# A change to a kernel

A Trainium2 kernel in Tile. Each change is traced through the code before it is run; then its result is given, and at the end why.

## The inputs

From the reference program:

~~~python
kernel_name = 'mk_prb_d2_jaxref_r4_85ad11'
~~~

The reference program's inputs, by name, type and shape:

~~~text
L0_attn_encodings: float32 [8, 1024, 256]
L0_attn_attn_W: float32 [256, 768]
L0_attn_attn_b: float32 [768]
L0_attn_out_W: float32 [256, 256]
L0_attn_out_b: float32 [256]
L0_ffn_router_w: float32 [256, 8]
L0_ffn_router_b: float32 [8]
L0_ffn_expert_w: float32 [8, 256, 256]
L0_ffn_expert_b: float32 [8, 256]
L1_attn_W1: float32 [512, 256]
L1_attn_b1: float32 [512]
L1_attn_W2: float32 [256, 512]
L1_attn_b2: float32 [256]
L1_attn_Wq: float32 [256, 256]
L1_attn_Wk: float32 [256, 256]
L1_attn_Wv: float32 [256, 256]
L1_attn_Wo: float32 [256, 256]
L1_ffn_W_exp: float32 [256, 1024]
L1_ffn_b_exp: float32 [1024]
L1_ffn_up_weights: float32 [10, 512, 2, 2]
L1_ffn_up_bias: float32 [1024]
L1_ffn_down_weights: float32 [10, 512, 2, 2]
L1_ffn_W_con: float32 [1024, 256]
L1_ffn_b_con: float32 [256]
L1_ffn_down_bias: float32 [256]
~~~

## The kernel

This version passes the check below. Parts that the changes do not touch are left out, as marked.

~~~python
import itertools
from collections import deque
from contextlib import ExitStack
import concourse.bass as bass
import concourse.tile as tile
from concourse import mybir
from concourse._compat import with_exitstack
F32 = mybir.dt.float32
F32R = mybir.dt.float32r
BF16 = mybir.dt.bfloat16
I32 = mybir.dt.int32
AF = mybir.ActivationFunctionType
# ... lines 13 to 17 left out
NTOK = 1024
D = 256
P = 128
NT = NTOK // P
NTT = NB * NT
NH = 16
NE = 8
NX = NTT + NE - 1
DH = 1024
NST = 10
LN_EPS = 1e-5
EPS = 1e-6
# ... lines 30 to 36 stand in the diff
EARLY = (1, 2)
GO = 64
PARTS = 3
IDLE = 1
DEFER = (2, 2)
# ... lines 42 to 48 left out
C_ID, C_NEG, C_TRI, C_TRU, C_CLAMP, C_CNT, C_DESC, C_ETA, C_P, C_IOTA, C_END = (
    0, 128, 256, 385, 513, 521, 649, 657, 659, 660, 660 + NX,
)
def chunks(src):
    return src.rearrange("(c p) f -> p c f", p=P)
@with_exitstack
def two_layers(ctx: ExitStack, tc: tile.TileContext, a: dict, out: bass.AP):
    nc = tc.nc
    PE, DVE, ACT, POOL, SP = nc.tensor, nc.vector, nc.scalar, nc.gpsimd, nc.sync
    const = ctx.enter_context(tc.tile_pool(name="const", bufs=1, reuse_waits="tile"))
    small = ctx.enter_context(tc.tile_pool(name="small", bufs=2, reuse_waits="tile"))
    dram = ctx.enter_context(tc.tile_pool(name="dram", bufs=1, space=DRAM))
    def load(pool, name, shape, src):
        t = pool.tile(shape, F32, tag=name, name=name)
        SP.dma_start(t, src)
        return t
    cst = load(const, "cst", [P, C_END], a["consts"])
# ... lines 66 to 72 stand in the diff
    iota = cst[:, C_IOTA : C_IOTA + NX]
    identb = const.tile([P, P], BF16, tag="identb", name="identb")
    DVE.tensor_copy(identb, ident)
    negmask = const.tile([P, 512], F32, tag="negmask", name="negmask")
    POOL.memset(negmask[:, : 512 - P], 0.0)
    POOL.tensor_copy(negmask[:, 512 - P :], cst[:, C_NEG : C_NEG + P])
    ones = const.tile([P, P], F32, tag="ones", name="ones")
    POOL.memset(ones, 1.0)
    half = const.tile([P, NT], F32, tag="half", name="half")
    POOL.memset(half, 0.5)
    nhalf = const.tile([P, NT], F32, tag="nhalf", name="nhalf")
    POOL.memset(nhalf, -0.5)
    masked = const.tile([P, 1], F32, tag="masked", name="masked")
    POOL.memset(masked, MASKED)
# ... lines 87 to 89 left out
    where = const.tile([P, NX], I32, tag="where", name="where")
    stack0 = [const.tile([P, 4, NTOK], BF16, tag=f"{k}0", name=f"{k}0") for k in "qk"]
    psum = ctx.enter_context(tc.tile_pool(name="psum", bufs=1, space=PSUM))
    roles, turns = {}, {}
    def assign(**to):
        for role, banks in to.items():
            roles[role], turns[role] = banks, itertools.cycle(banks)
    def bank(name, role="ms", shape=(P, 512), dt=F32):
        return psum.tile(list(shape), dt, tag=f"bank{next(turns[role])}", name=name)
    def any_bank(name):
        return bank(name, "any")
    def wide():
        assign(mx=(0, 1, 2), sc=(3, 4, 5), av=(6,), ms=(7,), any=(0, 3, 7, 4, 1, 6, 5, 2))
    def spill(name, shape, dt=F32):
        return [dram.tile(shape, dt, tag=f"{name}{b}", name=f"{name}{b}") for b in range(NB)]
# ... lines 105 to 113 stand in the diff
    y2_d = spill("y2", [P, NT, D])
    sorted_d = dram.tile([NX * P, D], F32, tag="sorted", name="sorted")
    mixed_d = dram.tile([NX * P, D], F32, tag="mixed", name="mixed")
    ew_d = dram.tile([NE * P, 4 * D], F32, tag="ew", name="ew")
    we_d = dram.tile([P, 2, 2 * DH], F32, tag="we", name="we")
    wc_d = dram.tile([2, DH, D], F32, tag="wc", name="wc")
    def split(src, hi, lo):
        ACT.copy(hi, src)
        DVE.tensor_tensor(lo, src, hi.bitcast(F32), ALU.subtract)
    def pair(pool, shape, tag, name, bufs=None):
        kw = {} if bufs is None else {"bufs": bufs}
        return tuple(
            pool.tile(shape, F32R, tag=tag + s, name=name + s, **kw) for s in ("_h", "_l")
        )
    def weight(pool, stage, name, shape, src):
        if stage is None:
            with tc.tile_pool(name=f"st_{name}", bufs=2, reuse_waits="tile") as p:
                stage = lambda n, name: p.tile([P, n], F32, tag="stage", name=name)
                return weight(pool, stage, name, shape, src)
        hi, lo = pair(pool, shape, name, name)
        for i, s in enumerate(src):
            n = 1
            for k in shape[2:]:
                n *= k
            t = stage(n, f"{name}_{i}")
            SP.dma_start(t[: shape[0]], s)
            split(t[: shape[0]], hi[:, i], lo[:, i])
        return hi, lo
    def stacked(pool, name, rows, k):
        m, n = sum(r.shape[0] for r in rows), rows[0].shape[-1]
# ... lines 144 to 146 left out
        to = 0
        for r in rows:
# ... lines 149 to 162 left out
    def two_rows(pool, name, rows):
        k = len(rows)
        out = stacked(pool, name, [r.unsqueeze(0) for r in (*rows, *rows)], k)
        one = pool.tile([2 * k, P], F32R, tag=name + "o", name=name + "o")
        DVE.tensor_copy(one, ones[0 : 2 * k])
        return one, out
    def products(ps, terms, first=None):
# ... lines 170 to 177 left out
    def layernorm(x, xn, n):
# ... lines 179 to 187 left out
        for t in range(nt):
            DVE.tensor_scalar(
                xn[:, t, :], x[:, t, :], mv[:, t, 0:1], rs[:, t : t + 1], ALU.subtract, ALU.mult
            )
    def transposing(src, dst, n):
        for c in range(2):
            ps = any_bank(f"tp_{n}_{c}")
            for i in range(4):
                PE.transpose(ps[:, i * P : (i + 1) * P], src[:, i, c * P : (c + 1) * P], ident)
            split(ps, dst[0][:, c], dst[1][:, c])
# ... lines 198 to 214 left out
    def residue(pool, prt, src, bias, n):
        r = pool.tile([P, 512], F32, tag="res", name=f"res_{n}")
        if bias is None:
            DVE.tensor_tensor(r, src, prt[:, 0], ALU.subtract)
        else:
            DVE.scalar_tensor_tensor(r, src, bias, prt[:, 0], ALU.add, ALU.subtract)
        ACT.copy(prt[:, 1], r)
        POOL.tensor_tensor(prt[:, 2], r, prt[:, 1], ALU.subtract)
    def put(dst, prt):
        SP.dma_start(dst.rearrange("s p f -> p s f"), prt)
# ... lines 225 to 231 stand in the diff
            swap = pool.tile([P, P], F32, tag=f"swap{s}", name=f"swap{s}")
            to = swap.rearrange("p (b e r) -> p b e r", e=2, r=1 << s)
            of = ident.rearrange("p (b e r) -> p b e r", e=2, r=1 << s)
            for i in range(2):
                POOL.tensor_copy(to[:, :, i, :], of[:, :, 1 - i, :])
            swaps.append(swap)
        yield
        def scaled(w, by, n):
            t = small.tile([P, D + 1], F32, tag="bft", name=f"bft_{n}")
# ... lines 241 to 273 stand in the diff
                        yield
                w = new
            return w
        def matrix(name, width):
            w = pool.tile([P, 8, D + 1], F32, tag="bfw", name=f"bfw{name}", bufs=3)
            w = w[:, :, :width]
# ... lines 280 to 286 stand in the diff
            PE.matmul(ps[:, : D + 1], m[:, c], w[:, c], start=True, stop=True)
            ACT.copy(new[:, c], ps[:, : D + 1])
            yield
        w = yield from across(new, coef[:, 0], coef[:, 1], range(7, NST), "u")
        DVE.tensor_tensor(bexp, upb, w[:, :, D], ALU.add)
        for dc in range(2):
            for h in range(2):
                ps = any_bank(f"wx_{dc}_{h}")
                for i in range(4):
                    PE.transpose(
                        ps[:, i * P : (i + 1) * P], w[:, 4 * h + i, dc * P : (dc + 1) * P], ident
                    )
                hi, lo = pair(pool, [P, 512], "we", f"we_{dc}_{h}", bufs=2)
                split(ps, hi, lo)
                at = dc * DH + h * 512
                for k, v in enumerate((hi, lo)):
# ... lines 303 to 310 stand in the diff
            hi, lo = pair(pool, [P, 512], "we", f"wc_{c}", bufs=2)
            split(ps, hi[:, :D], lo[:, :D])
            for k, v in enumerate((hi, lo)):
                SP.dma_start(wc_d[k, c * P : (c + 1) * P], v[:, :D].bitcast(F32))
            yield
    def prepare0(done):
        with ExitStack() as es:
            wp = es.enter_context(tc.tile_pool(name="w0", bufs=1, side="right", reuse_waits="tile"))
            work = es.enter_context(tc.tile_pool(name="wk0", bufs=2, side="right", reuse_waits="tile"))
            def load_x(b, h):
                t = work.tile([P, 4, D], F32, tag="x", name=f"x_{b}_{h}")
                SP.dma_start(
# ... lines 323 to 326 left out
            xs = [load_x(*halves[0])]
            rows = lambda n: [a[n][c * P : (c + 1) * P] for c in range(2)]
            stage = lambda n, name: work.tile([P, n], F32, tag="res", name=name)
            wvr = weight(wp, stage, "wvr0", [P, 2, D + NE], rows("wvr0"))
            bvr = two_rows(wp, "bvr0", [a["bvr0"]])
            bqk = load(wp, "bqk0", [P, 4], a["bqk0"])
            wqk = weight(wp, stage, "wqk0", [P, 2, 512], rows("wqk0"))
            xs.append(load_x(*halves[1]))
            zeros = wp.tile([P, 1, D], F32, tag="zeros", name="zeros")
            POOL.memset(zeros, 0.0)
            vals = [wp.tile([P, NH, 2, 16], F32, tag=f"v{i}", name=f"v0_{i}") for i in range(3)]
# ... lines 338 to 340 left out
            gates9 = wp.tile([P, NT, 3, NE + 1], F32, tag="gates9", name="gates9")
# ... lines 342 to 344 left out
            def choose(b, logits):
                n = f"a{b}"
                shape = [P, NT, NE]
# ... lines 348 to 367 left out
                return SP.dma_start(gates_d[b], gates9.rearrange("p t r e -> p t (r e)"))
            def norm(i):
                b, h = halves[i]
                x = xs[i]
                layernorm(x, x, f"a{b}_{h}")
                SP.dma_start(
                    xn_d[b][h * 512 : (h + 1) * 512].rearrange("(t p) d -> p t d", p=P), x
                )
            def flip(i):
                b, h = halves[i]
                xT = pair(work, [P, 2, 512], "xT", f"xT_a{b}_{h}")
                for _ in transposing(xs[i], xT, f"a{b}_{h}"):
# ... lines 380 to 384 left out
            for i, (b, h) in enumerate(halves):
                n = f"a{b}_{h}"
                xT = xT_next
                if h:
                    logits = small.tile([P, NT, NE], F32, tag="lg", name=f"lg_{n}")
                    after = None
                else:
                    carry = small.tile([P, 2, 1], F32, tag="carry", name=f"carry_{n}")
                    POOL.tensor_copy(carry, after)
                    after = carry
                late = work.tile([P, 2, 4, P + 1], F32, tag="later", name=f"later_{n}", bufs=1)
                for k in range(3, -1, -1):
                    t = 4 * h + k
                    ps = any_bank(f"v_{n}_{t}")
                    products(ps[:, : D + NE], by_token(xT, wvr, k), bvr)
                    v = next(turn)
                    put_values(v, ps)
# ... lines 402 to 409 stand in the diff
                        PE.matmul(
                            to[:, c], plain[:, c * P : (c + 1) * P], tri, start=True, stop=True
                        )
                    if after is None:
                        ACT.copy(late[:, :, k], to)
                    else:
                        for c in range(2):
                            ACT.activation(late[:, c, k], to[:, c], AF.Identity, bias=after[:, c])
                    after = late[:, :, k, P : P + 1]
                    yield
                for c in range(2):
                    to = later_d[b][c][:, h * 512 : (h + 1) * 512]
                    SP.dma_start(to.rearrange("p (k q) -> p k q", q=P), late[:, c, :, :P])
                if i + 1 < len(halves):
                    norm(i + 1)
                for c in range(2):
                    cols = slice(h * 512, (h + 1) * 512)
                    for j in range(2):
                        ps = any_bank(f"qk_{n}_{c}_{j}")
                        project(ps, wqk, j * D + c * P, xT, 0)
                        bias = bqk[:, 2 * j + c : 2 * j + c + 1]
                        prt = work.tile([P, 3, 512], BF16, tag="parts", name=f"prt_{n}_{c}_{j}", bufs=3)
                        ACT.activation(prt[:, 0], ps, AF.Identity, bias=bias)
                        residue(work, prt, ps, bias, f"{n}_{c}_{j}")
                        put(parts_d[0][b][j, c][:, :, cols], prt)
                        yield
                    if c == 0 and i + 1 < len(halves):
                        xT_next = flip(i + 1)
                        if i + 2 < len(halves):
                            xs.append(load_x(*halves[i + 2]))
                        yield
                if h == 0:
                    last = choose(b, logits)
                    done.append(b)
                    first = b * NX // NB
# ... lines 445 to 451 left out
            shape = [P, NTT, NE]
            tile8 = lambda name, bufs=None: small.tile(
                shape, F32, tag=name[:3], name=name, **({"bufs": bufs} if bufs else {})
# ... lines 455 to 465 left out
            at, tot = (work.tile(shape, F32, tag="res", name=n) for n in ("at", "tot"))
# ... lines 467 to 472 left out
            while s < NTT:
                new = work.tile(shape, F32, tag="x", name=f"inc_{s}")
# ... lines 475 to 490 left out
            while s < NE:
                new = small.tile([P, NE], F32, tag="end", name=f"end_{s}", bufs=3)
# ... lines 493 to 498 left out
            DVE.tensor_scalar(start, start, float(P), None, ALU.mult)
            DVE.tensor_tensor(at, at, inc, ALU.add)
            DVE.tensor_tensor(at, at, start.unsqueeze(1).to_broadcast(shape), ALU.add)
            DVE.tensor_tensor(at, at, hot_all, ALU.mult)
            pos = small.tile([P, NTT], F32, tag="pos", name="pos")
            DVE.tensor_reduce(pos, at, AX.X, ALU.add)
            DVE.tensor_copy(place, pos)
            DVE.tensor_tensor(
                there, iota.unsqueeze(1).to_broadcast(shape_x),
                end.unsqueeze(2).to_broadcast(shape_x), ALU.is_ge,
            )
            row = small.tile([P, NX], F32, tag="row", name="row")
            DVE.tensor_reduce(row, there.rearrange("p e x -> p x e"), AX.X, ALU.add)
            DVE.tensor_scalar(row, row, float(NE - 1), float(P), ALU.min, ALU.mult)
            DVE.tensor_tensor(row, row, part.to_broadcast([P, NX]), ALU.add)
            DVE.tensor_copy(where, row)
            yield
    def attention(layer, finish_with, ready=lambda b: None):
        causal = layer == 0
        n = "ab"[layer]
        per = 38 if causal else 64
        due = lambda i: int((i + 1) * PACE[layer]) > int(i * PACE[layer])
        units = [(b, g) for b in range(NB) for g in range(4)]
        sets = [stack0]
# ... lines 523 to 526 left out
        def load_stack(u):
            b, g = units[u]
            ready(b)
            c, gg = g // 2, g % 2
            for i in range(2):
# ... lines 532 to 541 stand in the diff
            diag = causal and k * 512 + w == (t + 1) * P
            for i, j in enumerate(heads):
                PE.matmul(
                    sc[:, i * w : (i + 1) * w],
                    q[0:96, j, t * P : (t + 1) * P], kk[0:96, j, k * 512 : k * 512 + w],
                    start=True, stop=True,
                )
            for i, j in enumerate(heads):
                top = mms[u][:, t, j, k : k + 1]
                s = sc[:, i * w : (i + 1) * w]
                if diag:
                    junk = small.tile([P, 512], BF16, tag="mxj", name=f"mxj_{n}_{u}_{t}_{k}_{j}")
                    DVE.tensor_tensor_reduce(
                        junk[:, :w], s, negmask[:, 512 - w :], 1.0, -3.0e38, ALU.add, ALU.max, top
# ... lines 556 to 558 left out
        def put_max(u):
            mm = mms.pop(u)
            nm = small.tile([P, 4, NT], F32, tag="nm", name=f"nm_{n}_{u}")
            if causal:
                mx = small.tile([P, NT, 4], F32, tag="mxs", name=f"mxs_{n}_{u}")
                DVE.tensor_reduce(mx, mm, AX.X, ALU.max)
                DVE.tensor_tensor(mx, mx, clamp.unsqueeze(2).to_broadcast([P, NT, 4]), ALU.max)
                POOL.tensor_scalar(nm, mx.rearrange("p t j -> p j t"), -1.0, None, ALU.mult)
            else:
                DVE.tensor_reduce(nm.rearrange("p j t -> p t j"), mm, AX.X, ALU.max, negate=True)
            prt = small.tile([P, 3, 4, NT], BF16, tag="nmp", name=f"nmp_{n}_{u}")
            r = small.tile([P, 4, NT], F32, tag="nmr", name=f"nmr_{n}_{u}")
# ... lines 571 to 574 left out
            yield
            ps = bank(f"nmt_{n}_{u}", "put")
            psb = ps[:96, : P // 2].bitcast(BF16)
            PE.transpose(psb, prt.rearrange("p r j t -> p (r j t)"), identb)
            rows = small.tile([96, P], BF16, tag="nmrow", name=f"nmrow_{n}_{u}")
# ... lines 580 to 600 stand in the diff
                mm = small.tile([P, NT, 4, 2], F32, tag="mm", name=f"mm_{n}_{u}")
                mms[u] = mm
                if causal:
                    POOL.memset(mm[:, 0:4, :, 1], -3.0e38)
                steps = []
                for t in range(NT):
                    top = (t + 1) * P if causal else NTOK
                    for k in range(2):
                        w = min(512, top - k * 512)
                        if w > 0:
                            steps += [(t, k, w, heads) for heads in together(w)]
# ... lines 612 to 623 left out
        steps = itertools.count()
        early = (next(steps) for _ in ahead)
        yield early
        with ExitStack() as es:
            wp = es.enter_context(tc.tile_pool(name=f"wa{n}", bufs=1, reuse_waits="tile"))
            work = es.enter_context(tc.tile_pool(name=f"wka{n}", bufs=2, reuse_waits="tile"))
            for i in range(1, NSET):
                sets.append([
                    wp.tile([P, 4, NTOK], BF16, tag=f"{k}{i}", name=f"{k}{i}{n}") for k in "qk"
                ])
                SP.dma_start(sets[i][1][96:99], stack0[1][96:99])
            finish, load_half, extra = finish_with(wp, work)
            later_work = deque()
            values = {}
            def load_values(u):
                b, g = units[u]
                v = work.tile([P, NT, 4, 32], F32, tag="vals", name=f"vals_{n}{u}", bufs=3)
                SP.dma_start(v, vals_d[layer][b][:, :, 4 * g : 4 * g + 4])
                values[u] = v
            def exp_step(u, h, kt, c0, heads):
                q, kk = sets[u % NSET]
                w, m = 512 - c0, len(heads)
                sc = bank(f"sc_{n}_{u}_{h}_{kt}_{heads[0]}", "sc")
                for i, j in enumerate(heads):
                    PE.matmul(
# ... lines 649 to 651 left out
                p = work.tile([P, 512], F32, tag="p", name=f"p_{n}_{u}_{h}_{kt}_{heads[0]}", bufs=11)
                ACT.activation(p[:, : m * w], sc[:, : m * w], AF.Exp, scale=0.25)
                if causal and kt >= 4 * h:
                    to = p[:, : m * w].rearrange("p (i f) -> p i f", i=m)[:, :, :P]
                    POOL.affine_select(
                        to, to, [[0, m], [1, P]], ALU.is_ge, 0.0, base=0, channel_multiplier=-1,
                    )
                return [p[:, i * w : (i + 1) * w] for i in range(m)]
            def weigh(u, av, kt, last, ps4, c0):
                for i in range(4):
                    PE.matmul(
                        av[32 * i : 32 * i + 32, c0:], values[u][:, kt, i], ps4[i],
                        start=(kt == 0), stop=(kt == last),
                    )
            def put_sums(u, h, av):
                b, g = units[u]
# ... lines 668 to 674 stand in the diff
                oT = pair(work, [P, 2, 512], "oT", f"oT_{m}", bufs=1)
                sums, scales = sums_d[layer][h][b], scale_d[layer][h][b]
                folded = lambda s: s.rearrange("j (w f) -> j w f", f=64)
                def compact(name, src):
                    t = small.tile([P, 64], F32, tag=name, name=f"{name}_{m}")
# ... lines 680 to 712 stand in the diff
                    split(v, oT[0][:, c, :], oT[1][:, c, :])
                    yield
                for _ in range(WAIT[layer]):
                    yield IDLE
                yield from finish(b, h, oT, more)
            for u in range(1, NSET - 1):
# ... lines 719 to 725 left out
            pending = deque()
            now = 0
            for u in range(len(units)):
                b, g = units[u]
                if u + NSET - 1 < len(units):
                    load_stack(u + NSET - 1)
                if u + 1 < len(units):
                    load_values(u + 1)
                for h in range(2):
                    last = 4 * h + 3 if causal else NT - 1
                    cell = {}
                    for kt in range(last + 1):
                        c0 = max(0, kt * P - h * 512) if causal else 0
                        ps4 = []
                        for heads in together(512 - c0):
                            ps4 += exp_step(u, h, kt, c0, heads)
                            next(early, None)
                            now += 1
                            idle = True
                            if later_work:
                                idle = next(later_work[0], later_work)
                                if idle is later_work:
                                    later_work.popleft()
                            if idle and due(now):
                                next(extra, None)
                            while pending and pending[0][0] <= now:
                                pending.popleft()[1]()
                        def block(u=u, h=h, kt=kt, last=last, ps4=ps4, c0=c0, cell=cell):
                            if kt == 0:
                                cell["av"] = bank(f"av_{n}_{u}_{h}", "av")
                            weigh(u, cell["av"], kt, last, ps4, c0)
                            if kt == last:
                                put_sums(u, h, cell["av"])
# ... lines 759 to 766 stand in the diff
    def finish0(wp, work, before):
        ready = []
        def load_half(b, h):
            x = work.tile([P, 4, D], F32, tag="x", name=f"xa_{b}_{h}", bufs=1)
            SP.dma_start(x, a["x"][b, h * 512 : (h + 1) * 512].rearrange("(t p) d -> p t d", p=P))
            g = work.tile([P, 4, 3 * (NE + 1)], F32, tag="gates", name=f"gates_{b}_{h}")
            SP.dma_start(g, gates_d[b][:, 4 * h : 4 * h + 4])
            return x, g
        def finish(b, h, oT, loaded):
            outw, b9 = ready
            x, g = loaded
            gT = work.tile([27, 512], F32R, tag="gT", name=f"gT_{b}_{h}", bufs=1)
            ps = bank(f"gt_{b}_{h}")
            for i in range(4):
                PE.transpose(ps[:27, i * P : (i + 1) * P], g[:, i], ident)
            DVE.tensor_copy(gT, ps[:27, :])
            yield
            for i in range(4):
                ps = bank(f"y_{b}_{h}_{i}")
                products(ps[:, :D], by_token(oT, outw, i), (gT[:, i * P : (i + 1) * P], b9))
                DVE.tensor_tensor(x[:, i, :], ps[:, :D], x[:, i, :], ALU.add)
                yield
            SP.dma_start(x1_d[b][:, 4 * h : 4 * h + 4], x)
        def behind():
            yield from itertools.islice(before, 24)
            rows = [a["outw"][c * P : (c + 1) * P] for c in range(2)]
            ready.append(weight(wp, None, "outw", [P, 2, D], rows))
            yield
            ready.append(stacked(wp, "bias9", [a["bias9"]] * 3, 2 * (NE + 1)))
            yield from before
            with ExitStack() as es:
                pool = es.enter_context(tc.tile_pool(name="wx", bufs=1, side="right", reuse_waits="tile"))
                folding = fold(pool)
                for i, _ in enumerate(itertools.chain(spread(pool), experts(pool))):
                    yield
                    if FOLD[0] <= i < FOLD[1] and (i - FOLD[0]) % FOLD[2] == 0:
                        if next(folding, 1) is None:
                            yield
                yield from folding
            es = ExitStack()
            w1 = es.enter_context(tc.tile_pool(name="w1", bufs=1, side="right", reuse_waits="tile"))
            weights.extend((es, weights1(w1)))
# ... lines 809 to 815 stand in the diff
            )
            hi, lo = pair(pool, [P, 512], "we", f"ew_{e}", bufs=2)
            split(t, hi, lo)
            for k, v in enumerate((hi, lo)):
                SP.dma_start(ew_d[e * P : (e + 1) * P, k * 512 : (k + 1) * 512], v.bitcast(F32))
            yield
    def experts(pool):
        scatters = []
# ... lines 824 to 844 stand in the diff
            ps = bank(f"et_{i}")
            for c in range(2):
                PE.transpose(ps[:, c * P : (c + 1) * P], xs[:, c * P : (c + 1) * P], ident)
            xt = pair(pool, [P, 2, P], "xt", f"xt_{i}", bufs=2)
            split(ps[:, :D], *(v.rearrange("p c t -> p (c t)") for v in xt))
            if i + 2 < NX:
                ready.append(fetch(i + 2))
# ... lines 852 to 860 stand in the diff
        w = src.shape[1]
        POOL.tensor_tensor(t[:, :w], src, half[:, :w], ALU.pow)
        return t[:, :w]
    def squares(y, ss, n):
        DVE.tensor_scalar(y, y, 8.0, -8.0, ALU.min, ALU.max)
        for t in range(y.shape[1]):
            junk = small.tile([P, D - 1], F32, tag="junk", name=f"junk_{n}", bufs=1)
            ACT.activation(junk, y[:, t, 1:], AF.Square, accum_out=ss[:, t : t + 1])
    def lifted(ss, n):
        y0 = small.tile([P, NT], F32, tag="y0", name=f"y0_{n}")
        y0 = y0[:, : ss.shape[1]]
        DVE.tensor_scalar(y0, ss, 1.0, EPS, ALU.add, ALU.add)
        return root("y0r", y0, n)
    def weights1(wp):
        rows = lambda n, k: [a[n][c * P : (c + 1) * P] for c in range(k)]
        b1 = load(wp, "b1", [P, 4], a["b1"])
        w1c = load(wp, "w1c", [P, 4], a["w1c"])
        DVE.tensor_tensor(b1, b1, w1c, ALU.subtract)
        b2 = load(wp, "b2", [P, 2], a["b2"])
        bcs = two_rows(wp, "bcon", [a["bcon"][0], a["bcon"][1]])
        with tc.tile_pool(name="st1", bufs=2, reuse_waits="tile") as p:
            stage = lambda n, name: p.tile([P, n], F32, tag="stage", name=name)
            w1t = weight(wp, stage, "w1t", [P, 2, 512], rows("w1t", 2))
            w2t = weight(wp, stage, "w2t", [P, 4, D], rows("w2t", 4))
            wqk = weight(wp, stage, "wqk1", [P, 2, 512], rows("wqk1", 2))
            wv = weight(wp, stage, "wv1", [P, 2, D], rows("wv1", 2))
        def load_x(b):
            x = wp.tile([P, NT, D], F32, tag="x", name=f"x1_{b}", bufs=2)
            SP.dma_start(x, x1_d[b])
            for t in range(NT):
                y = wp.tile([P, D], F32, tag="y", name=f"y_{b}_{t}", bufs=3)
                at = bass.IndirectOffsetOnAxis(ap=place[:, b * NT + t : b * NT + t + 1], axis=0)
                POOL.indirect_dma_start(y, None, mixed_d, at)
                gate = gate_all[:, b * NT + t : b * NT + t + 1]
# ... lines 895 to 905 left out
    def before1(weights, following):
        b1, b2, bcs, w1t, w2t, wqk, wv, load_x, norm, x_next, xn_next = weights
        with ExitStack() as es:
            wp = es.enter_context(tc.tile_pool(name="w1f", bufs=1, reuse_waits="tile"))
            work = es.enter_context(tc.tile_pool(name="wk1", bufs=2, reuse_waits="tile"))
# ... lines 911 to 913 left out
            we = pair(wp, [P, 2, DH], "we", "we")
            wc = pair(wp, [P, 8, D], "wc", "wc")
# ... lines 916 to 918 left out
            def hidden(name, ps, func, bias):
                f = work.tile([P, 512], F32, tag="f", name=f"f_{name}", bufs=2)
                ins = ACT.activation(f, ps, func, bias=bias)
# ... lines 922 to 928 left out
            def distance(b, xn):
# ... lines 930 to 945 left out
                dn = root("dn", t0, n)
# ... lines 947 to 1007 left out
            def butterfly(b, h, xT, x):
# ... lines 1009 to 1012 left out
                for k in range(8):
# ... lines 1014 to 1016 left out
                    for i in range(4):
                        cols = slice(i * P, (i + 1) * P)
                        to = acc[i // 2][:, i % 2 * D : i % 2 * D + D]
# ... lines 1020 to 1080 left out
    def finish1(wp, work):
# ... lines 1082 to 1086 left out
        def finish(b, h, oT, x):
# ... lines 1088 to 1098 left out
            POOL.tensor_tensor(x, x, o, ALU.add)
            SP.dma_start(
# ... lines 1101 to 1107 left out
    def ready(b):
        while len(done) <= b:
# ... lines 1110 to 1112 left out
    first = attention(0, lambda wp, work: finish0(wp, work, prepare), ready)
    second = attention(1, finish1)
    for _ in first:
# ... lines 1116 to 1120 left out
    for _ in second:
        pass
def _constants(np):
    c = np.zeros((P, C_END), np.float32)
    p = np.arange(P)
    c[:, C_ID : C_ID + P] = np.eye(P)
    c[:, C_NEG : C_NEG + P] = np.where(p[None, :] > p[:, None], -1e30, 0.0)
    c[:, C_TRI : C_TRI + P] = p[:, None] > p[None, :]
    c[:, C_TRI + P] = 1.0
# ... lines 1130 to 1136 stand in the diff
    c[:, C_P] = p
    c[:, C_IOTA:] = np.arange(NX)
    return c
def _layout(np, i):
    f = lambda name: np.asarray(i[name])
    def by_dim(w):
        v = w.reshape(*w.shape[:-1], 2, 8, 16)
        return np.swapaxes(v, -1, -2).reshape(w.shape)
    def columns(v):
        return np.moveaxis(v.reshape(*v.shape[:-1], -1, P), -1, 0)
    def pairs(w):
        own, fwd, bwd = (np.zeros((NST, DH), np.float32) for _ in range(3))
        for s in range(NST):
            v = w[s].reshape(-1, 1 << s, 2, 2)
            to = lambda p, q: np.stack([p, q], axis=1).reshape(DH)
            own[s] = to(v[:, :, 0, 0], v[:, :, 1, 1])
# ... lines 1153 to 1158 stand in the diff
    bq0, bk0, bv0 = (bq[:, 16 * j : 16 * j + 16].reshape(D) for j in range(3))
    up, upf, upb = pairs(f("L1_ffn_up_weights"))
    dn, dnf, dnb = pairs(f("L1_ffn_down_weights"))
    wexpt = np.concatenate([f("L1_ffn_W_exp").T, f("L1_ffn_b_exp")[:, None]], axis=1)
    arrays = {
        "x": f("L0_attn_encodings"),
        "consts": _constants(np),
        "wqk0": np.concatenate([by_dim(q0), by_dim(k0)], axis=1),
        "bqk0": np.concatenate([columns(by_dim(bq0)), columns(by_dim(bk0))], axis=1),
        "wvr0": np.concatenate([v0, f("L0_ffn_router_w")], axis=1),
        "bvr0": np.concatenate([bv0, f("L0_ffn_router_b")]),
        "ew": f("L0_ffn_expert_w"),
        "outw": f("L0_attn_out_W"),
        "bias9": np.concatenate([f("L0_ffn_expert_b"), f("L0_attn_out_b")[None]]),
        "w1t": f("L1_attn_W1").T,
        "b1": columns(f("L1_attn_b1")),
        "w1c": columns(f("L1_attn_W1")[:, 0]),
        "w2t": by_dim(f("L1_attn_W2").T),
        "b2": columns(by_dim(f("L1_attn_b2"))),
        "wqk1": np.concatenate([by_dim(f("L1_attn_Wq").T), by_dim(f("L1_attn_Wk").T)], axis=1),
        "wv1": f("L1_attn_Wv").T,
# ... lines 1180 to 1186 stand in the diff
    return {k: np.ascontiguousarray(v) for k, v in arrays.items()}
def kernel(**inputs):
    import numpy as np
    import concourse.bacc as bacc
    from concourse.bass_utils import run_bass_kernel_spmd
    nc = bacc.Bacc("TRN2", target_bir_lowering=False, num_devices=1)
    arrays, aps = {}, {}
    for name, v in _layout(np, inputs).items():
        arrays[f"in_{name}"] = v
        aps[name] = nc.dram_tensor(
            f"in_{name}", v.shape, mybir.dt.from_np(v.dtype), kind="ExternalInput"
        ).ap()
    out = nc.dram_tensor("out", (NB, NTOK, D), F32, kind="ExternalOutput").ap()
# ... lines 1200 to 1203 left out
~~~

## The check

Each version is built for the chip and then run in the instruction-level simulator with its race detector on. The run must end, and the outputs must be finite and agree with the reference within bounds. A version can fail by a data race, a semaphore race, a deadlock, NaN or inf, wrong values, a read of memory that it has not written, or a refusal by the build. The simulator fills memory that was never written with NaN and refuses most reads of bytes that still belong to an earlier tile. Tile gives a tile its slot at its first write; tiles of one tag take their slots in the order in which the code first writes them, while other ready work may be reordered; a deadlock over slots is found when the kernel is built. The race detector takes semaphore waits and drains, with what follows from them, as order. Queue order serves between TensorE's matmuls and transposes, except in the row-tile case below; on another engine it does not order a compute instruction's write after an earlier compute instruction's read, whatever the distance. It also counts as data races, when nothing orders them, two engines on one PSUM bank and 32-partition quadrant, reads included; two matmuls from different row tiles of one tiling mode into one bank and quadrant; and two Pool instructions in which different Q7 cores both read or both write the same 16 partitions, the cores being counted from each operand's start partition. A wait on an engine's compute instruction covers its earlier compute instructions. Most reads of SBUF or PSUM bytes last written under another tensor's name are refused, padding included.

## Change 1, to the kernel above

~~~diff
--- before.py
+++ after.py
@@ -30,7 +30,7 @@
 MASKED = -10000.0
 NSET = 3
 LEAD = (22, 28)
-SLOTS = (((0, 3), (0, 2), (0, 1)), ((0, 1), (0, 1), (0, 1), (1, 2), (1, 2), (2, 3)))
+SLOTS = (((0, 3, 1), (0, 2, 1), (0, 1, 1)), ((0, 1, 3), (1, 2, 2), (2, 3, 1)))
 R0 = dict(mx=(0, 1, 2), sc=(3, 4), av=(5,), ms=(6, 7), any=(6, 7), put=(6, 7), out=(6, 7))
 RF = dict(acc=(0, 1, 2), up=(3, 4), any=(5, 6, 7))
 RL = dict(any=(5, 6), mx=(7,), put=(7,))
@@ -66,7 +66,7 @@
     ident = cst[:, C_ID : C_ID + P]
     tri = cst[:, C_TRI : C_TRI + P + 1]
     clamp = cst[:, C_CLAMP : C_CLAMP + NT]
-    count = cst[:32, C_CNT : C_CNT + P]
+    count = cst[:, C_CNT : C_CNT + P].rearrange("p (h x) -> p h x", h=2)
     desc = cst[:, C_DESC : C_DESC + NE]
     eta = cst[:, C_ETA : C_ETA + 2]
     part = cst[:, C_P : C_P + 1]
@@ -105,9 +105,9 @@
     parts_d = [spill(f"parts{i}_", [2, 2, 3, P, NTOK], BF16) for i in range(2)]
     vals_d = [spill(f"vals{i}_", [P, NT, NH, 32]) for i in range(2)]
     later_d = spill("later", [2, P, NTOK])
-    weight_d = spill("weight", [2, NH, NT, P])
+    weight_d = spill("weight", [NH, NT, P])
     sums_d = [[spill(f"sums{i}{h}_", [NH, 32, 512]) for h in range(2)] for i in range(2)]
-    scale_d = [[spill(f"scale{i}{h}_", [2, NH, 512]) for h in range(2)] for i in range(2)]
+    scale_d = [[spill(f"scale{i}{h}_", [NH, 2, 512]) for h in range(2)] for i in range(2)]
     gates_d = spill("gates", [P, NT, 3 * (NE + 1)])
     xn_d = spill("xn", [NTOK, D])
     x1_d = spill("x1", [P, NT, D])
@@ -225,7 +225,8 @@
     def put_values(vals, ps):
         ACT.copy(vals[:, :, 0, :], ps[:, :D].rearrange("p (j d) -> p j d", d=16))
     def fold(pool):
-        coef = load(pool, "coef", [P, 6, NST, 8], a["coef"])
+        coef = load(pool, "coef", [P, 4, 3, 8], a["coef"])
+        wcoef = load(pool, "wcoef", [P, 2, 2, 7, 2, 8], a["wcoef"])
         upb = load(pool, "upb", [P, 8], a["upb"])
         swaps = []
         for s in range(7):
@@ -241,33 +242,46 @@
             t = t[:, : w.shape[1]]
             ACT.activation(t, w, AF.Copy, scale=by)
             return t
-        def within(own, other, stages, n):
-            m = None
+        def within(which, stages, n):
+            m, w = None, 1
             for s in stages:
+                own, other = (wcoef[:, which, i, s].rearrange("p b c -> p c b") for i in range(2))
                 new = pool.tile([P, 8, P], F32, tag="bfm", name=f"bfm{n}{s}", bufs=2)
+                if m is None:
+                    DVE.tensor_tensor(new[:, :, :2], own, other, ALU.add)
+                    m, w = new, 2
+                    yield
+                    continue
+                ps = any_bank(f"bf_{n}_{s}")
+                ps = ps[:, : 8 * w].rearrange("p (c j) -> p c j", c=8)
+                PE.matmul(ps, swaps[s], m[:, :, :w], start=True, stop=True)
                 for c in range(0, 8, 4):
-                    if m is not None:
-                        ps = any_bank(f"bf_{n}_{s}_{c}")
-                        PE.matmul(ps, swaps[s], m[:, c : c + 4], start=True, stop=True)
-                    for i in range(4):
-                        k = c + i
-                        one = ident if m is None else m[:, k]
-                        swapped = swaps[s] if m is None else ps[:, i * P : (i + 1) * P]
-                        t = scaled(one, own[:, s, k : k + 1], f"{n}_{s}_{k}")
-                        DVE.scalar_tensor_tensor(
-                            new[:, k], swapped, other[:, s, k : k + 1], t, ALU.mult, ALU.add
-                        )
-                    yield
-                m = new
+                    chunk = slice(c, c + 4)
+                    tmp = pool.tile([P, 4, P], F32, tag="bft", name=f"bft{n}{s}{c}", bufs=1)
+                    def view(t):
+                        pattern = "p c (b j) -> p c b j" if up_bits else "p c (j b) -> p c j b"
+                        return t[:, :, : 2 * w].rearrange(pattern, b=2)
+                    def entries(t):
+                        return t.unsqueeze(2 if up_bits else 3).to_broadcast(shape)
+                    def factors(t):
+                        return t[:, chunk].unsqueeze(3 if up_bits else 2).to_broadcast(shape)
+                    up_bits = which == 1
+                    shape = [P, 4, 2, w] if up_bits else [P, 4, w, 2]
+                    to = view(new[:, chunk])
+                    POOL.tensor_tensor(view(tmp), entries(m[:, chunk, :w]), factors(own), ALU.mult)
+                    DVE.tensor_tensor(to, entries(ps[:, chunk]), factors(other), ALU.mult)
+                    DVE.tensor_tensor(to, to, view(tmp), ALU.add)
+                m, w = new, 2 * w
+                yield
             return m
         def across(w, own, other, stages, n):
             for s in stages:
                 new = pool.tile([P, 8, D + 1], F32, tag="bfw", name=f"bfw{n}{s}", bufs=3)
                 new = new[:, :, : w.shape[2]]
                 for k in range(8):
-                    t = scaled(w[:, k], own[:, s, k : k + 1], f"{n}_{s}_{k}")
+                    t = scaled(w[:, k], own[:, s - 7, k : k + 1], f"{n}_{s}_{k}")
                     DVE.scalar_tensor_tensor(
-                        new[:, k], w[:, k ^ 1 << s - 7], other[:, s, k : k + 1], t,
+                        new[:, k], w[:, k ^ 1 << s - 7], other[:, s - 7, k : k + 1], t,
                         ALU.mult, ALU.add,
                     )
                     if k % 2:
@@ -280,7 +294,7 @@
             SP.dma_start(w, chunks(a[name]))
             return w
         w = matrix("wexpt", D + 1)
-        m = yield from within(coef[:, 0], coef[:, 2], range(6, -1, -1), "u")
+        m = yield from within(0, range(6, -1, -1), "u")
         new = pool.tile([P, 8, D + 1], F32, tag="bfw", name="bfwu", bufs=3)
         for c in range(8):
             ps = any_bank(f"bfu_{c}")
@@ -303,8 +317,8 @@
                     SP.dma_start(we_d[:, k, at : at + 512], v.bitcast(F32))
                 yield
         w = matrix("wcon", D)
-        w = yield from across(w, coef[:, 3], coef[:, 4], range(NST - 1, 6, -1), "d")
-        m = yield from within(coef[:, 3], coef[:, 5], range(7), "d")
+        w = yield from across(w, coef[:, 2], coef[:, 3], range(NST - 1, 6, -1), "d")
+        m = yield from within(1, range(7), "d")
         for c in range(8):
             ps = any_bank(f"bfd_{c}")[:, :D]
             PE.matmul(ps, m[:, c], w[:, c], start=True, stop=True)
@@ -402,8 +416,8 @@
                     plain = work.tile([P, D], F32, tag="plain", name=f"plain_{n}_{t}")
                     ACT.copy(plain, ps[:, :D])
                     ACT.copy(logits[:, t, :], ps[:, D : D + NE])
+                    yield
                     SP.dma_start(vals_d[0][b][:, t], v.rearrange("p j e d -> p j (e d)"))
-                    yield
                     ps = any_bank(f"later_{n}_{t}")
                     to = ps[:, : 2 * (P + 1)].rearrange("p (c q) -> p c q", c=2)
                     for c in range(2):
@@ -532,10 +546,13 @@
                 src = parts_d[layer][b][i, c].rearrange("s (d j) f -> (s d) j f", j=8)
                 src = src[:, 4 * gg : 4 * gg + 4, :]
                 to = 0
-                for s0, s1 in SLOTS[i]:
+                for s0, s1, times in SLOTS[i]:
                     m = 16 * (s1 - s0)
-                    SP.dma_start(sets[u % NSET][i][to : to + m], src[16 * s0 : 16 * s1])
-                    to += m
+                    each = src[16 * s0 : 16 * s1]
+                    if times > 1:
+                        each = each.unsqueeze(0).to_broadcast([times, m, 4, NTOK])
+                    SP.dma_start(sets[u % NSET][i][to : to + m * times], each)
+                    to += m * times
         def max_step(u, t, k, w, heads):
             q, kk = sets[u % NSET]
             sc = bank(f"mx_{n}_{u}_{t}_{k}_{heads[0]}", "mx")
@@ -580,21 +597,13 @@
             if causal:
                 psf = ps[:32, P : 2 * P]
                 PE.transpose(psf, nm.rearrange("p j t -> p (j t)"), ident)
-                e = small.tile([32, 2, P], F32, tag="e", name=f"e_{n}_{u}")
-                ACT.activation(e[:, 0], psf, AF.Exp, bias=masked[:32], scale=0.25)
-                POOL.tensor_scalar(e[:, 0], e[:, 0], 1.0, None, ALU.min)
-                POOL.tensor_tensor(e[:, 1], e[:, 0], count, ALU.mult)
+                e = small.tile([32, P], F32, tag="e", name=f"e_{n}_{u}")
+                ACT.activation(e, psf, AF.Exp, bias=masked[:32], scale=0.25)
+                POOL.tensor_scalar(e, e, 1.0, None, ALU.min)
                 b, g = units[u]
-                for i in range(2):
-                    SP.dma_start(
-                        weight_d[b][i, 4 * g : 4 * g + 4].rearrange("j t f -> (j t) f"), e[:, i]
-                    )
+                SP.dma_start(weight_d[b][4 * g : 4 * g + 4].rearrange("j t f -> (j t) f"), e)
             DVE.tensor_copy(rows, psb)
-            for i in range(3):
-                SP.dma_start(
-                    sets[u % NSET][0][96 + i : 97 + i].rearrange("o j (t f) -> o (j t) f", f=P),
-                    rows[32 * i : 32 * i + 32],
-                )
+            SP.dma_start(sets[u % NSET][0][96:99].rearrange("r j (t f) -> r (j t) f", f=P), rows)
         def max_stream():
             putting = iter(())
             for u in range(len(units)):
@@ -668,7 +677,7 @@
                 t = work.tile([P, 512], F32, tag="u", name=f"u_{n}_{u}_{h}")
                 ACT.copy(t, av)
                 dst = sums_d[layer][h][b][4 * g : 4 * g + 4]
-                SP.dma_start(dst.rearrange("j r f -> (j r) f"), t)
+                pending.append((now + 1, lambda: SP.dma_start(dst.rearrange("j r f -> (j r) f"), t)))
             def outputs(b, h):
                 more = load_half(b, h)
                 m = f"{n}_{b}_{h}"
@@ -680,33 +689,36 @@
                     SP.dma_start(t, folded(src))
                     return t
                 den = compact("den", sums[:, 16])
-                inv = small.tile([P, 64], F32, tag="inv", name=f"inv_{m}")
+                inv = small.tile([P, 2, 64], F32, tag="inv", name=f"inv_{m}")
                 if causal:
-                    common = weight_d[b][:, :, 4 * h : 4 * h + 4].rearrange("i j t f -> i j (t f)")
-                    e, ec = compact("we", common[0]), compact("wc", common[1])
+                    e = compact("we", weight_d[b][:, 4 * h : 4 * h + 4].rearrange("j t f -> j (t f)"))
+                    ec = small.tile([P, 64], F32, tag="wc", name=f"wc_{m}")
+                    POOL.tensor_tensor(ec, e, count[:, h], ALU.mult)
                     POOL.tensor_tensor(den, den, ec, ALU.add)
-                DVE.reciprocal(inv, den)
-                SP.dma_start(folded(scales[0]), inv)
+                DVE.reciprocal(inv[:, 0], den)
                 if causal:
-                    POOL.tensor_tensor(e, e, inv, ALU.mult)
-                    SP.dma_start(folded(scales[1]), e)
+                    POOL.tensor_tensor(inv[:, 1], e, inv[:, 0], ALU.mult)
+                for i in range(1 + causal):
+                    SP.dma_start(folded(scales[:, i]), inv[:, i])
                 yield
-                def operand(name, c, src):
-                    t = work.tile([P, 512], F32, tag=name, name=f"{name}_{m}_{c}", bufs=1 if causal else 2)
+                k = 1 + causal
+                def operand(name, c, src, shape=(P, 512)):
+                    t = work.tile(
+                        list(shape), F32, tag=name, name=f"{name}_{m}_{c}", bufs=1 if causal else 2
+                    )
                     SP.dma_start(t, src)
                     return t
                 for c in range(2):
                     heads = slice(8 * c, 8 * c + 8)
-                    each = lambda i: scales[i, heads].unsqueeze(1).to_broadcast([8, 16, 512])
                     v = operand("num", c, sums[heads, :16])
-                    r = operand("scale", c, each(0))
+                    each = scales[heads, :k].rearrange("j i f -> j (i f)")
+                    r = operand("scale", c, each.unsqueeze(1).to_broadcast([8, 16, 512 * k]), (P, 512 * k))
                     if causal:
                         late = operand("late", c, later_d[b][c][:, h * 512 : (h + 1) * 512])
-                        share = operand("share", c, each(1))
-                    POOL.tensor_tensor(v, v, r, ALU.mult)
+                    POOL.tensor_tensor(v, v, r[:, :512], ALU.mult)
                     yield from itertools.repeat(IDLE, REST[layer])
                     if causal:
-                        POOL.tensor_tensor(late, late, share, ALU.mult)
+                        POOL.tensor_tensor(late, late, r[:, 512:], ALU.mult)
                         yield from itertools.repeat(IDLE, REST[layer])
                         POOL.tensor_tensor(v, v, late, ALU.add)
                         yield from itertools.repeat(IDLE, REST[layer])
@@ -759,8 +771,8 @@
                                 if units[u][1] == 3:
                                     later_work.append(outputs(units[u][0], h))
                         pending.append((now + LAG, block))
-            for _, f in pending:
-                f()
+            while pending:
+                pending.popleft()[1]()
             for g in (*later_work, extra):
                 for _ in g:
                     pass
@@ -809,7 +821,7 @@
         return finish, load_half, behind()
     def spread(pool):
         for e in range(NE):
-            t = pool.tile([P, 512], F32, tag="ewf", name=f"ewf_{e}", bufs=2)
+            t = pool.tile([P, 512], F32, tag="ewf", name=f"ewf_{e}", bufs=1)
             SP.dma_start(
                 t.rearrange("p (c f) -> p c f", c=2),
                 a["ew"][e].rearrange("(c p) f -> p c f", p=P),
@@ -824,21 +836,26 @@
         for b in range(NB):
             for i in range(NT):
                 t = b * NT + i
-                xs = pool.tile([P, D], F32, tag="xs", name=f"xs_{t}", bufs=3)
-                SP.dma_start(xs, xn_d[b][i * P : (i + 1) * P])
+                if i % 2 == 0:
+                    xs = pool.tile([P, 2, D], F32, tag="xs", name=f"xs_{t}", bufs=2)
+                    SP.dma_start(xs, chunks(xn_d[b][i * P : (i + 2) * P]))
                 at = bass.IndirectOffsetOnAxis(ap=place[:, t : t + 1], axis=0)
-                ins = POOL.indirect_dma_start(sorted_d, at, xs, None).ins
+                ins = POOL.indirect_dma_start(sorted_d, at, xs[:, i % 2], None).ins
                 for other in scatters:
                     tc.declare_no_dep(ins, other, reason="no token has another's place")
                 scatters.append(ins)
                 yield
         def fetch(i):
-            xs = pool.tile([P, D], F32, tag="xs", name=f"xe_{i}", bufs=3)
-            SP.dma_start(xs, sorted_d[i * P : (i + 1) * P])
+            if i % 2 == 0:
+                m = min(2, NX - i)
+                xs = pool.tile([P, 2, D], F32, tag="xe", name=f"xe_{i}", bufs=2)
+                SP.dma_start(xs[:, :m], chunks(sorted_d[i * P : (i + m) * P]))
+                fetched.append(xs)
             w = pool.tile([P, 2, 2, D], F32R, tag="ew", name=f"ew_{i}", bufs=2)
             at = bass.IndirectOffsetOnAxis(ap=where[:, i : i + 1], axis=0)
             POOL.indirect_dma_start(w.rearrange("p k c f -> p (k c f)"), None, ew_d, at)
-            return xs, w
+            return fetched[-1][:, i % 2], w
+        fetched = []
         ready = [fetch(0), fetch(1)]
         for i in range(NX):
             xs, w = ready.pop(0)
@@ -852,9 +869,13 @@
             yield
             ps = bank(f"ey_{i}")
             products(ps[:, :D], by_token(xt, (w[:, 0], w[:, 1]), 0))
-            y = pool.tile([P, D], F32, tag="y", name=f"ey_{i}", bufs=2)
-            ACT.copy(y, ps[:, :D])
-            SP.dma_start(mixed_d[i * P : (i + 1) * P], y)
+            if i % 2 == 0:
+                y = pool.tile([P, 2, D], F32, tag="y", name=f"ey_{i}", bufs=1)
+            ACT.copy(y[:, i % 2], ps[:, :D])
+            if i % 2 or i == NX - 1:
+                SP.dma_start(
+                    chunks(mixed_d[(i - i % 2) * P : (i + 1) * P]), y[:, : i % 2 + 1]
+                )
             yield
     def root(name, src, n):
         t = small.tile([P, NT], F32, tag=name, name=f"{name}_{n}")
@@ -1130,7 +1151,8 @@
     c[:, C_TRU : C_TRU + P] = p[:, None] < p[None, :]
     masked = NTOK - 1 - (np.arange(NT)[None, :] * P + p[:, None])
     c[:, C_CLAMP : C_CLAMP + NT] = np.where(masked > 0, 4.0 * MASKED, -3e38)
-    c[:, C_CNT : C_CNT + P] = NTOK - 1 - (p[:, None] % NT * P + p[None, :])
+    q = np.arange(NTOK).reshape(2, 8, 64)[:, p % 8]
+    c[:, C_CNT : C_CNT + P] = (NTOK - 1 - q).transpose(1, 0, 2).reshape(P, P)
     c[:, C_DESC : C_DESC + NE] = np.arange(NE, 0, -1)
     c[:, C_ETA : C_ETA + 2] = 1.0
     c[0, C_ETA] = -1.0
@@ -1153,6 +1175,13 @@
             fwd[s] = to(v[:, :, 0, 1], v[:, :, 1, 0])
             bwd[s] = to(v[:, :, 1, 0], v[:, :, 0, 1])
         return own, fwd, bwd
+    def by_bit(own, other):
+        out = np.zeros((2, 7, 2, DH), np.float32)
+        for s in range(7):
+            bit = np.arange(DH) >> s & 1
+            out[0, s, bit, np.arange(DH)] = own[s]
+            out[1, s, 1 - bit, np.arange(DH)] = other[s]
+        return out
     w = f("L0_attn_attn_W").reshape(D, NH, 48)
     bq = f("L0_attn_attn_b").reshape(NH, 48)
     q0, k0, v0 = (w[:, :, 16 * j : 16 * j + 16].reshape(D, D) for j in range(3))
@@ -1180,7 +1209,8 @@
         "wo1": f("L1_attn_Wo").T,
         "wexpt": wexpt,
         "upb": columns(f("L1_ffn_up_bias")),
-        "coef": columns(np.stack([up, upf, upb, dn, dnb, dnf])),
+        "coef": columns(np.stack([up, upf, dn, dnb])[:, 7:]),
+        "wcoef": columns(np.stack([by_bit(up, upb), by_bit(dn, dnf)])),
         "wcon": f("L1_ffn_W_con"),
         "bcon": np.tile(np.stack([f("L1_ffn_b_con"), f("L1_ffn_down_bias")]), 2),
     }
~~~

### Trace

1. The hunks in order.
 - `SLOTS` gains a repeat count.
 - `count` becomes a [P,2,64] view of `cst`.
 - `weight_d` loses its leading 2; `scale_d` becomes [NH,2,512].
 - `coef` shrinks, `wcoef` [P,2,2,7,2,8] is new; `within` is rewritten with tags "bfm" and "bft" in `pool`; `across` indexes `s - 7`.
 - In `prepare0` a `yield` moves above the `vals_d` store.
 - `load_stack` uses broadcast loads; `put_max` stores one `e` and one `rows`.
 - `put_sums` appends its store to `pending`.
 - `outputs` uses `inv` [P,2,64] and one joined scale load.
 - The tail drain becomes `while pending`.
 - "ewf" gets one buffer; "xs", "xe" and "y" are paired.
 - The constants, `by_bit`, `coef` and `wcoef` layouts follow.

2. Does `SLOTS` keep the rows? Old K order: slots 0,0,0,1,1,2, at 16 rows each. New: `(0, 1, 3)` fills rows 0-47 with slot 0, `(1, 2, 2)` rows 48-79 with slot 1, `(2, 3, 1)` rows 80-95 with slot 2. Q is 48+32+16 = 96 as before. The repeated dimension is on the DRAM source, and the Trainium skill's DMA page lets a source repeat. The destination walks partitions in dim 0 only. The rows agree.

3. Does `within` build the same matrix? Its first stage writes `new[:, :, :2]`, then w = 2, 4, 8, 16, 32, 64. The matmul's free size is 8w: 16 at first, 64 at w=8, 512 at w=64, which is one bank. Six such stages bring w to 128, so `m[:, c]` is fully written. For "u", s runs 6 to 0 and the new bit is the lowest, `(j b)`, so columns end in order b6..b0; for "d", s runs 0 to 6 and the new bit is the highest, `(b j)`. `by_bit` puts `own` at the row's own bit and `other` at the opposite one, so each product lands in the column whose bit belongs to it. The pairs are `(up, upb)` and `(dn, dnf)`, as the old `coef` 0,2 and 3,5. POOL reads `m`, `own` and `tmp`, all SBUF; only DVE reads `ps`. Legal, and the values match.

4. `across` uses coefficient slots 0,1 for up (`up, upf`) and 2,3 for down (`dn, dnb`), with stages 7..9 at indices 0..2. The array is `[:, 7:]`. Agreement.

5. Does `count` match the folded layout? In `compact`, partition p is head p//8, window p%8, 64 values each. The host takes `arange(1024).reshape(2, 8, 64)[:, p % 8]`, giving half h, window p%8. `NTOK - 1 - q` then has the old meaning, and `count[:, h]` is [P,64]. The single `rows` store takes 96 partitions, r over 32 (j t) rows, into three partitions of q: the same bytes as the three old stores.

6. Do the paired "xs", "xe" and "y" tiles hold? `fetch(0)` loads two blocks, `fetch(1)` uses the second half. With NX = NTT + 7 and NTT a multiple of 8, NX is odd, so the last fetch has m=1 and reads half 0 only. `y` is stored after its odd half, or at i = NX-1 with one half. Each half is written before the store. Closed.

7. The scale path: `folded(scales[:, i])` writes `inv[:, i]` for i in 0..k-1, and the load takes `scales[heads, :k]` joined to 512k columns. In layer 1, k=1 and only `inv[:, 0]` is used. Written before read in program order.

8. Now `put_sums`. The old code issued the store at once. The new line is `pending.append((now + 1, lambda: SP.dma_start(...)))`. Is it still traced before the reader of `sums_d`? `block` at `kt == last` runs `put_sums(u, h, cell["av"])`, and then for g = 3 `later_work.append(outputs(units[u][0], h))`. The reader inside `outputs` is `den = compact("den", sums[:, 16])`, whose `SP.dma_start(t, folded(src))` comes before any `yield`.

9. Run it for layer 0, u = 3, h = 0, the first outputs, with `later_work` empty. Let the last block be popped at now = N. Then `pending` gains (N+1, store) at its right end and `later_work` gains the generator. The inner while tests the front: the store is due at N+1 > N, so it is not run, even if the deque is otherwise empty. The next step sets `now += 1`, then executes `idle = next(later_work[0], later_work)` before `while pending and pending[0][0] <= now`. So the load of `sums[:, 16]` is traced first and the store of heads 12-15 afterwards. Any block queued in front of the store and due later than N+1 delays it further, because only `pending[0]` is looked at.

10. Could LAG, on a left-out line, make this path vanish by pushing every last block into the tail drain? The tag "p" has 11 buffers and every step takes one until its `weigh` runs, so LAG likely stays below about that. After u=3, h=0 there are eight kt of h=1, with four one-head steps at width 512 for kt 0 to 4 alone. The block is popped inside the step loop. The escape does not exist.

11. Does another ordering rescue it? Tile derives dependencies from program order, so a load traced before the store gets a write-after-read edge: the store waits for the load. Earlier writes to `sums_d[0][0][0]` come from g = 0, 1, 2 only, heads 0-11. Row 16 of heads 12-15 has no writer before the load in any schedule. The tile is a DRAM tile of its own, and nothing else has filled those bytes.

12. Consequence: the load of `den` for partitions 96-127 reads never-written DRAM, which is NaN filled. The same order affects `num`, if its load is traced before the store. In the tail, `while pending` drains the stores before `later_work` runs, so the last outputs are right; the first are not.

13. Remaining: the moved `yield` in `prepare0` delays a `vals_d` store, but `done.append(b)` comes after all k of both halves, so readers behind `ready(b)` still follow. "ewf" at one buffer only serialises.

14. Forecast: the layout changes hold, but the deferred store puts the first read of `sums_d` for heads 12-15 ahead of its write on every schedule. The first fault expected is a read of DRAM that was never written; the NaN it carries is the same fault seen later.

Verdict before the run: it reads memory that it has not written, or goes out of bounds (chance of passing: 5 in 100).

### Result

The version produced NaN or inf.

~~~text
NonfiniteError: sums00_0_135 has 2048 nan elements, 25%
~~~

## Trying a fix

Step 9 found this fault. `sums00_0` is layer 0, half 0, batch 0; `den` reads `sums[:, 16]`, 16 × 512 = 8192 elements, and heads 12-15 are the 2048 NaN, 25%. Queueing `outputs` behind its store in `pending` supplies the order and keeps the deferral.

~~~diff
--- before.py
+++ after.py
@@ -770,5 +770,7 @@
                                 put_sums(u, h, cell["av"])
                                 if units[u][1] == 3:
-                                    later_work.append(outputs(units[u][0], h))
+                                    pending.append(
+                                        (now + 1, lambda: later_work.append(outputs(units[u][0], h)))
+                                    )
                         pending.append((now + LAG, block))
             while pending:
~~~

`pending` is first in, first out, so the store from `put_sums` is always traced before `outputs` enters `later_work`, in both layers; the tail empties `pending` before it lists `later_work`. The outputs start some steps later, which shifts the interleaving with `extra` and could disturb slots. The two "u" buffers suffice; few blocks stand ahead of a store. A second fault in the rewritten `within` or the paired tiles may still show. Chance of passing: 80 in 100.

The patched version passed the check.

The run confirms that `outputs` queued behind its store ends the NaN, and the whole change then passes, though it was not run on a chip. The patch cures the fault and keeps the deferral; the outputs only start some steps later. No other printed reader needs mending. That few blocks stand ahead of a store rests on the left-out value of `LAG`; no run tested a hunk alone.

## Why change 1 failed

The rule comes from the code and Tile's tracking: dependencies follow traced order, so a store traced after a load of the same bytes can only wait for that load. Before the change, `put_sums` called `SP.dma_start` directly, ahead of `later_work.append`, and that protected the load in `outputs`. A chip would be harmed too (not run): `den` would take whatever those DRAM bytes held.

The trace in hindsight. The forecast named the right fault; the run reported it by its NaN rather than as a refused read. Steps 8, 9 and 11 decided it.

One false detail, in step 3: "POOL reads `m`, `own` and `tmp`". That line writes `tmp` and reads only `m` and `own`; DVE reads `tmp`. The conclusion there is unaffected.

Step 10 rests on the left-out value of `LAG`. Step 13 leans on the partly left-out `ready`. The patched version keeps every other hunk of the change, so its pass agrees with the closings of steps 2 to 7, though no run tested one of those hunks alone.

To carry over. When a store is moved into a deferred queue, find the first statement meant to read what it stored, and check that the queue still traces the store before that read. The reader may start earlier, as long as its read is traced after the store.
